# A change to a kernel

A Trainium2 kernel in raw Bass. Each change is traced through the code before it is run; then its result is given, and at the end why.

## The inputs

From the reference program:

~~~python
kernel_name = 'mk_gnn_preln_d4_gnn_r16_9e0f8b'
~~~

The reference program's inputs, by name, type and shape:

~~~text
x: float32 [6250, 96]
src: int32 [100000]
dst: int32 [100000]
L0_gnn_qW: float32 [96, 96]
L0_gnn_kW: float32 [96, 96]
L0_gnn_vW: float32 [96, 96]
L1_gnn_W: float32 [96, 96]
L1_gnn_b: float32 [96]
L3_gnn_W1: float32 [96, 96]
L3_gnn_b1: float32 [96]
L3_gnn_W2: float32 [96, 96]
L3_gnn_b2: float32 [96]
~~~

## The kernel

This version passes the check below. Parts that the changes do not touch are left out, as marked.

~~~python
from contextlib import ExitStack
import concourse.bass as bass
from concourse import mybir
ALU = mybir.AluOpType
ACT = mybir.ActivationFunctionType
AX = mybir.AxisListType
F32, F16, BF16, F8 = mybir.dt.float32, mybir.dt.float16, mybir.dt.bfloat16, mybir.dt.float8e4
I32, U16, U8 = mybir.dt.int32, mybir.dt.uint16, mybir.dt.uint8
P = 128
NODES, EDGES, D, HEADS = 6250, 100000, 96, 4
DH = D // HEADS
TILES = -(-NODES // P)
LAST = NODES - (TILES - 1) * P
GROUP = 2 * P
GROUPS = -(-NODES // GROUP)
WIDE = GROUPS * GROUP
PAIRS = (TILES + 1) // 2
BTILES = 2 * PAIRS
RUN = 36
TWOS_RUN = RUN // 2
# ... lines 21 to 26 left out
CHUNKS = GROUPS // CHUNK
CP = 2 * CHUNKS
HIGH_D, LOW_D = 8, 16
# ... lines 30 to 32 left out
BANK = 4
UP = -(-GROUPS // BANK)
HOMES = 5
AV = D + HEADS + 1
RING = 7
BODIES = TILES // RING
# ... lines 39 to 48 left out
STEPS, ALPHA, BETA = 10, 0.1, 0.9
THETA = BETA ** STEPS + ALPHA * sum(BETA ** i for i in range(STEPS))
class Sig:
    def __init__(self, k, name, start=0):
        self.sem = k.top.enter_context(k.nc.semaphore(name))
        self.base = start
        if start:
            k.pe.sem_inc(self.sem, start)
        k.sigs.append(self)
    def at(self, n):
        return self.base + n
class Again(Sig):
    def __init__(self, k, old, n):
        self.sem, self.base = old.sem, n
        k.sigs.append(self)
class Beat(Sig):
    def __init__(self, k, name, per, primed=True):
        super().__init__(k, name, per if primed else 0)
        self.per = per
    def at(self, X, e):
        return X * self.per + (e + 1 + self.base)
class Kernel:
    def __init__(self, nc, top):
        self.nc, self.top, self.sigs = nc, top, []
        self.v, self.a, self.pe, self.pool, self.sp = nc.vector, nc.scalar, nc.tensor, nc.gpsimd, nc.sync
    def sig(self, name, start=0):
        return Sig(self, name, start)
    def buf(self, ctx, name, shape, dt):
        return ctx.enter_context(self.nc.sbuf_tensor(name, shape, dt))
    def bank(self, ctx, name, dt=F32):
        return ctx.enter_context(self.nc.psum_tensor(name, [P, 2048 // mybir.dt.size(dt)], dt))
    def settle(self, eng):
        eng.sem_inc(self.spare.sem, 1)
def over(ap, n):
    return ap.unsqueeze(2).to_broadcast([ap.shape[0], ap.shape[1], n])
# ... lines 84 to 87 left out
def tiles_of(b):
    return slice(b * RING, (b + 1) * RING)
def signals(k):
# ... lines 91 to 94 left out
    k.ln_x, k.ln_sum, k.ln_mean, k.ln_cen, k.ln_sq, k.ln_var, k.ln_vare, k.ln_std, k.ln_rstd, k.ln_h = (
        k.sig(x) for x in ("ln_x", "ln_sum", "ln_mean", "ln_cen", "ln_sq", "ln_var", "ln_vare", "ln_std", "ln_rstd",
                           "ln_h"))
# ... lines 98 to 104 left out
    k.bt, k.val, k.counted, k.before, k.same, k.prod, k.ranked, k.rank, k.hot_r, k.placed, k.slots_out = (
        k.sig(x) for x in ("bt", "val", "counted", "before", "same", "prod", "ranked", "rank", "hot_r", "placed",
                           "slots_out"))
    k.codes, k.decoded, k.planes = k.sig("codes"), k.sig("decoded"), k.sig("planes")
    k.base1, k.full_s, k.full_ps, k.filled_s = (k.sig(x) for x in ("base1", "full_s", "full_ps", "filled_s"))
    attention_signals(k)
    k.most_s, k.most_ps, k.verdict = (k.sig(x) for x in ("most_s", "most_ps", "verdict"))
# ... lines 112 to 117 stand in the diff
        pool.iota(k.dpid[:], [[P, 2]], base=FIRST_D, channel_multiplier=1, allow_small_or_imprecise_dtypes=True)
        pool.iota(k.count1[:], [[1, P]], base=1, channel_multiplier=0,
                  allow_small_or_imprecise_dtypes=True).then_inc(k.const_raw.sem, 1)
        pool.wait_ge(k.const_raw.sem, k.const_raw.at(1))
        pool.affine_select(out=k.ident[:], in_=k.ident[:], compare_op=ALU.not_equal, fill=1.0, base=0,
# ... lines 123 to 125 left out
    def vector():
        v.memset(k.X[:, TILES - 1, :], 0.0).then_inc(k.x_zero.sem, 1)
        for i in range(2):
            v.memset(k.aT[i][D:D + 1, :], 1.0)
        v.wait_ge(k.consts.sem, k.consts.at(1))
        v.tensor_copy(k.identb[:], k.ident[:]).then_inc(k.ident_b.sem, 1)
    def sync():
        sp.dma_start(k.dall[:], dst_in.rearrange("(p e) -> p e", p=SCAN)).then_inc(k.dall_in.sem, 16)
        sp.dma_start(k.X[:, 0:TILES - 1, :],
                     x_in[0:NODES - LAST, :].rearrange("(k p) f -> p k f", p=P)).then_inc(k.x_in.sem, 16)
    def scalar():
        a.wait_ge(k.x_zero.sem, k.x_zero.at(1))
        a.dma_start(k.X[0:LAST, TILES - 1, :], x_in[NODES - LAST:NODES, :]).then_inc(k.x_in.sem, 16)
        qw, kw, vw, w1, b1, w31, b31, w32, b32 = ws
        for i, w in enumerate((qw, kw, vw)):
            a.dma_start(k.wq[:, i * D:(i + 1) * D], w).then_inc(k.params_in.sem, 16)
        for b_, w, bias in zip(k.wl, (w1, w31, w32), (b1, b31, b32)):
            a.dma_start(b_[0:D, :], w).then_inc(k.params_in.sem, 16)
            a.dma_start(b_[D:D + 1, :], bias.rearrange("(a n) -> a n", a=1)).then_inc(k.params_in.sem, 16)
    gpsimd(), vector(), scalar(), sync()
def load_edges(k, src_in, dst_in):
    v, a, pe, pool, sp = k.v, k.a, k.pe, k.pool, k.sp
    with ExitStack() as ctx:
# ... lines 149 to 154 left out
        norm = Norm(k)
        early = 4
        a_turn = 3
        def gpsimd():
            pool.iota(bound[:], [[GROUP, GROUPS]], base=0, channel_multiplier=0,
                      allow_small_or_imprecise_dtypes=True).then_inc(k.bound_in.sem, 1)
            for b in range(BODIES):
                pool.wait_ge(k.ln_h.sem, k.ln_h.at(b + 1))
                t = tiles_of(b)
                pool.tensor_tensor(k.X[:, t, :], k.X[:, t, :], k.H[:, t, :], ALU.add).then_inc(k.x_plus.sem, 1)
# ... lines 165 to 184 left out
        def tensor():
            pe.wait_ge(k.consts.sem, k.consts.at(1))
            pe.wait_ge(k.below.sem, k.below.at(2))
            pe.matmul(pc[0:1, 0:GROUPS], k.ones[0:SCAN, 0:1], below[:], start=True, stop=True).then_inc(k.first_ps.sem, 1)
        def load(eng, g, buf_, arr):
            at = eng.value_load(first[0:1, g:g + 1], min_val=0, max_val=EDGES - CAP)
            eng.dma_start(buf_[:, g, :], arr[bass.ds(at, CAP)].rearrange("(p r) -> p r", p=P)).then_inc(k.edges_in.sem, 16)
# ... lines 192 to 202 left out
        def sync():
            sp.wait_ge(k.first.sem, k.first.at(2))
            for g in range(GROUPS):
                load(sp, g, k.es, src_in)
        gpsimd(), vector(), tensor(), scalar(), sync()
        norm.end()
        for e in (v, a, pe, pool, sp):
            e.wait_ge(k.edges_in.sem, k.edges_in.at(32 * GROUPS))
            e.wait_ge(k.ln_h.sem, k.ln_h.at(0))
class Norm:
    def __init__(self, k):
        self.k = k
        self.mean, self.var, self.rstd = k.col
    def center(self, b):
        k, v, t = self.k, self.k.v, tiles_of(b)
        v.tensor_reduce(self.mean[:, t], k.X[:, t, :], AX.X, ALU.add).then_inc(k.ln_sum.sem, 1)
        v.wait_ge(k.ln_sum.sem, k.ln_sum.at(b + 1))
        v.tensor_scalar(self.mean[:, t], self.mean[:, t], 1.0 / D, None, ALU.mult).then_inc(k.ln_mean.sem, 1)
        v.wait_ge(k.ln_mean.sem, k.ln_mean.at(b + 1))
        v.tensor_tensor(k.H[:, t, :], k.X[:, t, :], over(self.mean[:, t], D), ALU.subtract).then_inc(k.ln_cen.sem, 1)
    def square(self, b):
        k, a, t = self.k, self.k.a, tiles_of(b)
        a.wait_ge(k.ln_cen.sem, k.ln_cen.at(b + 1))
        a.square(k.T[:, t, :], k.H[:, t, :]).then_inc(k.ln_sq.sem, 1)
    def variance(self, b):
        k, v, t = self.k, self.k.v, tiles_of(b)
        v.wait_ge(k.ln_sq.sem, k.ln_sq.at(b + 1))
        v.tensor_reduce(self.var[:, t], k.T[:, t, :], AX.X, ALU.add).then_inc(k.ln_var.sem, 1)
        v.wait_ge(k.ln_var.sem, k.ln_var.at(b + 1))
        v.tensor_scalar(self.var[:, t], self.var[:, t], 1.0 / D, EPS_LN, ALU.mult, ALU.add).then_inc(k.ln_vare.sem, 1)
    def deviation(self, b):
# ... lines 234 to 239 stand in the diff
        v.reciprocal(self.rstd[:, t], self.rstd[:, t]).then_inc(k.ln_rstd.sem, 1)
        v.wait_ge(k.ln_rstd.sem, k.ln_rstd.at(b + 1))
        v.scalar_tensor_tensor(k.H[:, t, :], k.H[:, t, :], 0.0, over(self.rstd[:, t], D),
                               ALU.max, ALU.mult).then_inc(k.ln_h.sem, 1)
    def end(self):
        k = self.k
        for s in (k.ln_sum, k.ln_mean, k.ln_cen, k.ln_sq, k.ln_var, k.ln_vare, k.ln_std, k.ln_rstd, k.ln_h):
            s.base += BODIES
def layernorm(k):
    norm = Norm(k)
    def vector():
        for turn in range(BODIES + 2):
            if turn >= 2:
                norm.scale(turn - 2)
            if 1 <= turn <= BODIES:
                norm.variance(turn - 1)
            if turn < BODIES:
                norm.center(turn)
    def scalar():
        for turn in range(BODIES + 1):
            if turn >= 1:
                norm.deviation(turn - 1)
            if turn < BODIES:
                norm.square(turn)
    vector(), scalar()
    norm.end()
class Linear:
    def __init__(self, k, ctx, name, src, w, cols, bias, finish):
        self.k, self.src, self.w, self.cols, self.finish = k, src, w, cols, finish
        self.rows_in = D + 1 if bias else D
        self.tr = [k.bank(ctx, f"{name}_tr{i}") for i in range(2)]
        self.mm = [k.bank(ctx, f"{name}_mm{i}") for i in range(4)]
# ... lines 272 to 302 left out
    def end(self):
        k = self.k
        for s, n in ((k.lin_tr, 2), (k.lin_copied, 2), (k.lin_mm, RING), (k.lin_out, RING)):
            s.base += n * BODIES
# ... lines 307 to 309 left out
        def tensor():
            lin.transposes(0)
            for i in range(BODIES):
                if i + 1 < BODIES:
                    lin.transposes(i + 1)
                lin.products(i)
# ... lines 316 to 322 left out
        def vector():
            for i in range(BODIES):
                lin.outputs(i, k.v)
# ... lines 326 to 331 left out
class Folded:
    PARTS = ((0, 4), (4, RING))
    def __init__(self, k, bank, src, w, ready, finish, second=None):
        self.k, self.bank, self.src, self.w, self.ready, self.finish = k, bank, src, w, ready, finish
        self.second = second
# ... lines 337 to 370 left out
    def output(self, b, h):
        k, n = self.k, 2 * b + h
        j0, j1 = self.PARTS[h]
        eng, finish = self.finish[b // BODIES]
# ... lines 375 to 378 left out
    def last(self):
# ... lines 380 to 385 left out
    def end(self):
        k = self.k
        for s in (k.lin_tr, k.lin_copied, k.lin_mm, k.lin_out):
            s.base += 2 * BODIES * len(self.w)
class Projection:
    PAIR = 2
    def __init__(self, k, ctx):
        self.k = k
        k.q2 = k.H[:].bitcast(F16)
        self.w2 = k.buf(ctx, "wq_squares", [D, 3 * D], F32)
        self.w = k.buf(ctx, "wq_scaled", [D, 3 * D], F32)
        self.unit = k.buf(ctx, "q_unitb", [P, 3], F32)
        self.per_unit = k.buf(ctx, "q_per_unit", [P, 3], F32)
        self.turned = k.bank(ctx, "q_turned")
        self.out = ctx.enter_context(k.nc.psum_tensor("q_out", [P, self.PAIR, 512], F32))
# ... lines 401 to 466 left out
    def high(self, g):
        k, a = self.k, self.k.a
        a.wait_ge(k.lin_mm.sem, k.lin_mm.at(g + 1))
        for of, hi, _ in self.places(g):
            x = a.activation(hi, of, ACT.Copy)
        x.then_inc(k.q_hi.sem, 1)
    def low(self, g):
        k, v = self.k, self.k.v
        v.wait_ge(k.q_hi.sem, k.q_hi.at(g + 1))
        for of, hi, lo in self.places(g):
            x = v.tensor_tensor(lo, of, hi, ALU.subtract)
        x.then_inc(k.q_lo.sem, 1)
    def end(self):
        k = self.k
        for e in (k.v, k.a, k.pe, k.pool, k.sp):
            e.wait_ge(k.q_lo.sem, k.q_lo.at(GROUPS))
            e.wait_ge(k.q_per.sem, k.q_per.at(5))
            e.wait_ge(k.kv_zero.sem, k.kv_zero.at(2))
        for s in (k.lin_tr, k.lin_copied, k.lin_mm):
            s.base += GROUPS
# ... lines 487 to 492 left out
def bucket_edges(k, projection):
    v, a, pe, pool, sp = k.v, k.a, k.pe, k.pool, k.sp
    with ExitStack() as ctx:
# ... lines 496 to 498 left out
        base = k.buf(ctx, "base", [P, GROUPS], F32)
# ... lines 500 to 508 left out
        half = TWOS_RUN // 2
        near = [k.buf(ctx, f"near{i}", [P, 2, half, RUN], BF16) for i in range(2)]
        far = [k.buf(ctx, f"far{i}", [P, 2, half, TWOS_RUN], BF16) for i in range(2)]
        before = [k.buf(ctx, f"before{i}", [P, TILES, 2], BF16) for i in range(2)]
# ... lines 513 to 523 left out
        filled, second = (k.buf(ctx, x, [P, BTILES, GROUPS], U16) for x in ("filled_slots", "second_half"))
# ... lines 525 to 584 left out
        def decode(h):
            of = slice(*parts[h])
            v.wait_ge(k.slots_out.sem, k.slots_out.at(parts[h][1]))
            bits = placed[:, :, of].bitcast(U16)
# ... lines 589 to 600 left out
        def planes(h):
            of = slice(*parts[h])
            bits = placed[:, :, of].bitcast(U16)
# ... lines 604 to 645 left out
        def gpsimd():
            pool.iota(base[:], [[GROUP, GROUPS]], base=0, channel_multiplier=0,
                      allow_small_or_imprecise_dtypes=True).then_inc(k.base1.sem, 1)
            pool.memset(tile0, 0.0).then_inc(k.base1.sem, 1)
# ... lines 650 to 763 left out
    k.rows_in = [Beat(k, f"at_rows{i}", 32, primed=False) for i in range(HOMES)]
# ... lines 765 to 771 left out
    k.q_in, k.denom, k.inverse, k.normed = (Beat(k, f"at_{x}", 2) for x in ("q_in", "denom", "inverse", "normed"))
    k.ratio, k.totalled, k.degreed = (Beat(k, f"at_{x}", 2) for x in ("ratio", "totalled", "degreed"))
    k.added, k.added2 = k.sig("added"), k.sig("added2")
    k.row_out, k.col_out = ([Beat(k, f"at_{x}{b}", n) for b in range(2)] for x, n in (("row_out", 16 * CHUNKS + 16), ("col_out", 16)))
    k.out_c = Beat(k, "at_out_c", 2 * UP)
    k.av_set = k.sig("av_set")
def attention_and_adjacency(k, ctx):
    v, a, pe, pool, sp = k.v, k.a, k.pe, k.pool, k.sp
    rows = [k.rows[:, i, :, :, :] for i in range(HOMES)]
# ... lines 781 to 792 left out
    wv = [k.buf(ctx, f"wv{i}", [P, CHUNK, AV], F32) for i in range(2)]
    rden = [k.buf(ctx, f"rden{i}", [P, HEADS], F32) for i in range(2)]
# ... lines 795 to 803 stand in the diff
    pc = [k.bank(ctx, f"pc_{i}") for i in range(2)]
    LAG, SENT, SP_LAG = 5, 7, 9
    last_tiles = TILES - 2 * (PAIRS - 1)
    last_chunks = last_tiles * CHUNKS
    def lagged(X, c, lag, first, chunks):
# ... lines 809 to 816 left out
    def load_rows(X, e):
        sp.wait_ge(k.turned.sem, k.turned.at(X, e - HOMES))
        k.settle(sp)
        load_slot_rows(k, 2 * X + e // CHUNKS, e)
    def turn_counts(X, e):
        b, u = e // CHUNKS, units(e)
        g0, g1 = u[0][1], u[-1][1] + u[-1][2]
        if e % CHUNKS == 0:
            sp.wait_ge(k.col_out[b].sem, k.col_out[b].at(X, -1))
            k.settle(sp)
        sp.wait_ge(k.out_c.sem, k.out_c.at(X, u[-1][0]))
# ... lines 828 to 835 left out
    def sync_step(X, c, first=False, chunks=CP):
# ... lines 837 to 876 left out
    def factors(X, e):
# ... lines 878 to 883 left out
        sixteen, half, place = (ss[b][:, i, :, :].unsqueeze(2) for i in range(1, 4))
        high = [P, GROUPS, HIGH_D, 2]
        low = [P, GROUPS, LOW_D // 2, 2]
# ... lines 887 to 904 left out
    def invert(X, b):
        v.wait_ge(k.denom.sem, k.denom.at(X, b))
        v.reciprocal(rden[b][:], rden[b][:]).then_inc(k.inverse.sem, 1)
    def vector_step(X, c, first=False, chunks=CP):
# ... lines 909 to 948 left out
    def gpsimd_step(X, c, first=False, chunks=CP):
# ... lines 950 to 1006 left out
    def tensor_step(X, c, first=False, chunks=CP):
# ... lines 1008 to 1023 left out
    def exponent(X, e):
# ... lines 1025 to 1027 left out
        a.activation(wv[i][:, :, D:D + HEADS], sc[i][:].rearrange("p (g h) -> p g h", h=HEADS), ACT.Exp,
                     scale=k.score_unit[:]).then_inc(k.exped.sem, 1)
# ... lines 1030 to 1046 left out
    def copy_sums(X, e):
        b = e // CHUNKS
        a.wait_ge(k.summed.sem, k.summed.at(X, e))
        a.wait_ge(k.normed.sem, k.normed.at(X, b - 2))
        a.activation(sums[b][:], pr[:, 0:AV], ACT.Copy).then_inc(k.totalled.sem, 1)
    def scalar_step(X, c, first=False, chunks=CP):
# ... lines 1053 to 1059 left out
        for x, e in lagged(X, c, 1, first, chunks):
            evacuate(x, e)
            widen(x, e)
# ... lines 1063 to 1069 stand in the diff
            for c in range(lag, CP):
# ... lines 1071 to 1079 stand in the diff
            v.memset(wv[i][:, :, AV - 1:AV], 1.0).then_inc(k.av_set.sem, 1)
        turned = HIGH_D // 2
        v.tensor_copy(highs[:, 0:turned, :], over(k.count1[:, turned - 1:HIGH_D - 1], 2)).then_inc(k.av_set.sem, 1)
# ... lines 1083 to 1144 stand in the diff
    k.w2_set, k.unit_root, k.shrunk = (k.sig(x) for x in ("w2_set", "unit_root", "shrunk"))
    k.u_set, k.exps, k.prods, k.hi, k.res, k.lo, k.hi2, k.res2, k.lo2 = (
        k.sig(x) for x in ("u_set", "exps", "prods", "hi", "res", "lo", "hi2", "res2", "lo2"))
    k.low, k.sums, k.den_ok, k.inv, k.msg = (k.sig(x) for x in ("low", "sums", "den_ok", "inv", "msg"))
    k.agg = k.sig("agg", 1)
    k.deg0, k.deg_sqrt, k.deg_rec, k.deg_end = (k.sig(x) for x in ("deg0", "deg_sqrt", "deg_rec", "deg_end"))
    k.begun, k.part = k.sig("begun"), k.sig("part")
    k.z_sum, k.uf, k.u_hi, k.u_res, k.u_ready = (k.sig(x) for x in ("z_sum", "uf", "u_hi", "u_res", "u_ready"))
    k.ended, k.scaled = k.sig("ended"), k.sig("scaled")
    k.unit, k.unit_ps, k.per_unit = (k.sig(x) for x in ("unit", "unit_ps", "per_unit"))
    k.x_out = k.sig("x_out")
def edge_signals(k):
    k.e_all, k.e_in, k.e_ix, k.e_row = (k.sig(x) for x in ("e_all", "e_in", "e_ix", "e_row"))
    k.e_rel, k.e_hot = k.sig("e_rel", 1), k.sig("e_hot", 1)
    k.e_sum, k.e_acc = k.sig("e_sum", 1), k.sig("e_acc", 1)
    k.e_qk, k.e_score, k.e_clip, k.e_exp, k.e_pub, k.e_rows, k.e_zero = (
# ... lines 1161 to 1168 stand in the diff
        g0 = RING * p + (BANK - 1) * odd
        src = k.c_d[r * RING:(r + 1) * RING, :, g0 * GROUP:(g0 + BANK) * GROUP]
        k.sp.dma_start(k.ring[r][:].rearrange("p (t e) -> p t e", t=RING),
                       src.rearrange("t p e -> p t e")).then_inc(k.ring_in[r].sem, 16)
    def loads(self, i, r0=0):
        k, sp = self.k, self.k.sp
# ... lines 1175 to 1182 left out
    def products(self, i, u_last, folded):
        k, pe, odd = self.k, self.k.pe, i % BODIES % 2
        U, ready = self.U[i // BODIES], u_last[i // BODIES]
        for r in range(RING):
# ... lines 1187 to 1197 left out
                    t.then_inc(k.done.sem, 1)
            if r < RING - 1:
# ... lines 1200 to 1205 stand in the diff
            self.loads(i, 0 if i else early)
            if ended and i >= 2:
                ended(i - 2)
        if ended:
            ended(n - 2)
            ended(n - 1)
    def tensor(self, u_last, folded):
        for i in range(len(self.U) * BODIES):
            self.products(i, u_last, folded)
        folded.last()
    def end(self):
# ... lines 1217 to 1233 stand in the diff
            return bank[:, 0:4 * D].rearrange("p (w h d) -> p w h d", w=2, h=2)
        def vector():
            v.memset(U[:, :, cols - 1:cols], 1.0).then_inc(k.u_set.sem, 1)
            product(0)
            remainders(0)
            center(1)
            norm.variance(1)
# ... lines 1241 to 1252 stand in the diff
                v.wait_ge(k.agg.sem, k.agg.at(i))
                tiles = tiles_of(i)
                for h, (j0, j1) in enumerate(Folded.PARTS):
                    for j in range(j0, j1):
                        t = RING * i + j
                        v.wait_ge(k.low.sem, k.low.at(t + 1))
                        v.tensor_tensor(dn[:, j, :, :], lo[:, j, :, :], halves(ps[j])[:, :, 0, :], ALU.add).then_inc(k.sums.sem, 1)
                        v.tensor_scalar(k.ideg[:, t:t + 1], ps[j][:, cols - 1:cols], UNIT, None, ALU.mult).then_inc(k.free.sem, 1)
                    if j1 == RING:
                        v.wait_ge(k.free.sem, k.free.at(RING * i + RING))
                        v.tensor_scalar(k.rc[:, tiles], k.ideg[:, tiles], 1.0, None, ALU.max).then_inc(k.deg0.sem, 1)
# ... lines 1264 to 1278 left out
                v.wait_ge(k.deg_sqrt.sem, k.deg_sqrt.at(i + 1))
                v.reciprocal(k.rc[:, tiles], k.rc[:, tiles]).then_inc(k.deg_rec.sem, 1)
# ... lines 1281 to 1284 left out
                norm.variance(i)
                norm.scale(i)
                v.wait_ge(k.deg_rec.sem, k.deg_rec.at(i + 1))
                begin(k, i)
# ... lines 1289 to 1295 stand in the diff
            v.scalar_tensor_tensor(Y[:, tiles_of(b), :], k.H[:, tiles_of(b), :], 0.25, k.T[:, tiles_of(b), :],
                                   ALU.mult, ALU.mult).then_inc(k.prods.sem, 1)
        def remainders(b):
            t = tiles_of(b)
            v.wait_ge(k.hi.sem, k.hi.at(b + 1))
            v.tensor_tensor(k.T[:, t, :], k.T[:, t, :], U[:, t, 0:D], ALU.subtract).then_inc(k.res.sem, 1)
            v.wait_ge(k.hi2.sem, k.hi2.at(b + 1))
            v.tensor_tensor(Y[:, t, :], Y[:, t, :], U[:, t, 2 * D:3 * D], ALU.subtract).then_inc(k.res2.sem, 1)
        def scalar():
            for b in range(BODIES):
                t = tiles_of(b)
                if b:
                    a.wait_ge(k.ln_h.sem, k.ln_h.at(b + 1))
# ... lines 1309 to 1316 stand in the diff
                a.activation(U[:, t, D:2 * D], k.T[:, t, :], ACT.Copy, scale=LO)
                a.wait_ge(k.res2.sem, k.res2.at(b + 1))
# ... lines 1319 to 1328 stand in the diff
                    a.wait_ge(k.done.sem, k.done.at(RING * i + j + 1))
                    a.activation(lo[:, j, :, :], halves(ps[j])[:, :, 1, :], ACT.Copy, scale=1.0 / LO).then_inc(k.low.sem, 1)
                tiles = tiles_of(i)
                a.wait_ge(k.deg0.sem, k.deg0.at(i + 1))
                a.sqrt(k.rc[:, tiles], k.rc[:, tiles]).then_inc(k.deg_sqrt.sem, 1)
# ... lines 1334 to 1338 left out
                a.activation(Ua[:, tiles, 0:D], k.T[:, tiles, :], ACT.Copy).then_inc(k.hi.sem, 1)
                a.wait_ge(k.res.sem, k.res.at(i + 1))
                a.activation(Ua[:, tiles, D:2 * D], k.T[:, tiles, :], ACT.Copy, scale=LO).then_inc(k.u_ready.sem, RING)
        def tensor():
            pe.wait_ge(k.u_set.sem, k.u_set.at(1))
            for i in range(BODIES):
                blocks.products(i, [k.lo2], folded)
            first_products()
        def first_products():
# ... lines 1348 to 1358 left out
            for r in range(RING - 1):
                begin_panel(r)
                for half in range(2):
                    panel(r, range(half * there // 2, (half + 1) * there // 2))
                    folded.piece(BODIES - 1, 2 * r + half - 2)
            pe.wait_ge(k.u_ready.sem, k.u_ready.at(TILES))
            for r in range(RING - 1):
                panel(r, range(there, TILES))
# ... lines 1367 to 1379 stand in the diff
        folded.end()
        blocks.end()
        for s, n in ((k.hi, 1), (k.res, 1), (k.exps, 1), (k.prods, 1), (k.hi2, 1), (k.res2, 1), (k.lo2, 1),
                     (k.low, RING), (k.sums, RING), (k.den_ok, 2), (k.inv, 2), (k.msg, 4), (k.agg, 1), (k.begun, 1),
                     (k.part, 1), (k.deg0, 1), (k.deg_sqrt, 1), (k.deg_rec, 1)):
            s.base += n * BODIES
def degree_columns(k, unit, rc_is_there=False):
    v, a = k.v, k.a
    columns = (k.g, k.dinv) if rc_is_there else (k.g, k.dinv, k.rc)
    def vector():
        v.tensor_scalar(k.g[:], k.odeg[:, 0:TILES], 1.0, None, ALU.max).then_inc(k.deg0.sem, 1)
        v.tensor_scalar(k.dinv[:], k.ideg[:], 1.0, None, ALU.add).then_inc(k.deg0.sem, 1)
        if not rc_is_there:
            v.tensor_scalar(k.rc[:], k.ideg[:], 1.0, None, ALU.max).then_inc(k.deg0.sem, 1)
        for n, t in enumerate(columns):
            v.wait_ge(k.deg_sqrt.sem, k.deg_sqrt.at(n + 1))
            v.reciprocal(t[:], t[:]).then_inc(k.deg_rec.sem, 1)
        v.wait_ge(k.deg_rec.sem, k.deg_rec.at(len(columns)))
        v.scalar_tensor_tensor(k.g[:], k.g[:], unit * BETA, k.rc[:], ALU.mult, ALU.mult)
        v.tensor_scalar(k.dinv_out[:], k.dinv[:], 1.0 / SCALE, None, ALU.mult)
        v.reciprocal(k.out[:], k.rc[:]).then_inc(k.deg_end.sem, 1)
        v.wait_ge(k.deg_end.sem, k.deg_end.at(1))
        v.tensor_scalar(k.out[:], k.out[:], 1.0 / (SCALE * THETA), None, ALU.mult).then_inc(k.deg_end.sem, 1)
        v.wait_ge(k.deg_end.sem, k.deg_end.at(2))
    def scalar():
        for n, t in enumerate(columns):
            a.wait_ge(k.deg0.sem, k.deg0.at(n + 1))
            a.sqrt(t[:], t[:]).then_inc(k.deg_sqrt.sem, 1)
# ... lines 1408 to 1426 left out
class Unit:
    def __init__(self, k, ctx, bank):
        self.k, self.bank = k, bank
        self.w2 = k.buf(ctx, "w1_squares", [D + 1, D], F32)
        self.unit = k.buf(ctx, "unit34", [P, D], F32)
        self.per_unit = k.buf(ctx, "per_unit34", [P, D], F32)
# ... lines 1433 to 1435 left out
    def sums(self):
        k, pe = self.k, self.k.pe
        pe.wait_ge(k.w2_set.sem, k.w2_set.at(1))
        pe.matmul(self.bank[:, 0:D], k.ones[0:D + 1, :], self.w2[:], start=True, stop=True).then_inc(k.unit_ps.sem, 1)
    def bound(self):
        k, v = self.k, self.k.v
        v.wait_ge(k.unit_ps.sem, k.unit_ps.at(1))
        v.tensor_scalar(self.unit[:], self.bank[:, 0:D], 1.01 * 2 * D, 1e-30, ALU.mult, ALU.max).then_inc(k.unit.sem, 1)
    def root(self):
# ... lines 1445 to 1447 left out
    def power(self):
        k, v, unit = self.k, self.k.v, self.unit
        v.wait_ge(k.unit_root.sem, k.unit_root.at(1))
        v.tensor_scalar(unit[:].bitcast(I32), unit[:].bitcast(I32), EXPONENT, None, ALU.bitwise_and).then_inc(k.unit.sem, 1)
        v.wait_ge(k.unit.sem, k.unit.at(2))
# ... lines 1453 to 1462 stand in the diff
    res = [k.buf(ctx, f"r2_{j}", [P, D], F32) for j in range(RING)]
    unit = Unit(k, ctx, bank)
    norm = Norm(k)
    last = STEPS - 1
# ... lines 1467 to 1469 left out
            sp.wait_ge(k.done.sem, k.done.at(RING * n["at"] + r + 1 - RING))
            k.settle(sp)
            sp.dma_start(k.ring[r][:, 0:WIDE], k.t_d[RING * n["body"] + r, :, :]).then_inc(k.ring_in[r].sem, 16)
    def products(n):
        for r in range(RING):
            pe.wait_ge(k.free.sem, k.free.at(RING * n["at"] + r + 1 - RING))
            pe.wait_ge(k.ring_in[r].sem, k.ring_in[r].at(16 * n["at"] + 16))
            k.settle(pe)
            w = k.ring[r][:, 0:WIDE].bitcast(F8).rearrange("p (g e h) -> p g e h", e=P, h=2)
            for t in range(TILES):
                if r == 0 and t == TILES - RING:
                    pe.wait_ge(k.u_ready.sem, k.u_ready.at(TILES * n["step"] + TILES))
# ... lines 1482 to 1512 left out
        def bodies(step, U, Un, first=0):
# ... lines 1514 to 1518 left out
        yield from bodies(0, Ua, Ub, 1 if eng in (pe, sp) else 0)
# ... lines 1520 to 1541 left out
            v.wait_ge(k.uf.sem, k.uf.at(RING * n["at"] + RING))
# ... lines 1543 to 1590 left out
    blocks = Blocks(k, ps, [Ua, Ub], 2 * D)
    folded = Folded(k, bank, k.T, k.wl[1:3], k.agg, [
# ... lines 1593 to 1637 left out
    def scalar():
        for i in range(both):
            b, t = i % BODIES, tiles_of(i % BODIES)
            for j in range(RING):
                a.wait_ge(k.free.sem, k.free.at(RING * i + j + 1 - RING))
                a.wait_ge(k.done.sem, k.done.at(RING * i + j + 1))
                a.activation(lo[:, j, :], ps[j][:, D:2 * D], ACT.Copy, scale=1.0 / LO).then_inc(k.low.sem, 1)
# ... lines 1645 to 1648 left out
            if i < BODIES:
                a.wait_ge(k.shrunk.sem, k.shrunk.at(b + 1))
                a.activation(Ub[:, t, 0:D], k.T[:, t, :], ACT.Copy).then_inc(k.hi2.sem, 1)
                a.wait_ge(k.res2.sem, k.res2.at(b + 1))
                a.activation(Ub[:, t, D:2 * D], k.T[:, t, :], ACT.Copy, scale=LO).then_inc(k.lo2.sem, 1)
    def store(i):
# ... lines 1655 to 1658 left out
        for j0, j1 in parts:
            t0, t1 = RING * b + j0, min(RING * b + j1, TILES - 1)
            sp.wait_ge(k.lin_out.sem, k.lin_out.at(2 * i + (1 if j1 < RING else 2)))
            sp.dma_start(out[t0 * P:t1 * P, :].rearrange("(k p) f -> p k f", p=P), k.X[:, t0:t1, :]).then_inc(k.x_out.sem, 16)
    def store_last():
        a.wait_ge(k.lin_out.sem, k.lin_out.at(2 * both))
        a.dma_start(out[NODES - LAST:NODES, :], k.X[0:LAST, TILES - 1, :]).then_inc(k.x_out.sem, 16)
# ... lines 1666 to 1672 stand in the diff
    sp.dma_start(out[0:NODES - LAST, :].rearrange("(k p) f -> p k f", p=P),
                 k.X[:, 0:TILES - 1, :]).then_inc(k.x_out.sem, 16)
    sp.dma_start(out[NODES - LAST:NODES, :], k.X[0:LAST, TILES - 1, :]).then_inc(k.x_out.sem, 16)
# ... lines 1676 to 1687 stand in the diff
        self.src = k.buf(ctx, "e_src", [SCAN, COLS], I32)
        self.dst = k.buf(ctx, "e_dst", [SCAN, COLS], I32)
        self.ix = k.buf(ctx, "e_ixb", [SCAN, 2], I32)
# ... lines 1691 to 1699 left out
        self.ps = k.bank(ctx, "e_ps")
# ... lines 1701 to 1718 left out
    def sum(self, loads, key, width, attend=False):
# ... lines 1720 to 1769 left out
        def scalar():
            with a.Fori(0, COLS) as e:
                a.wait_ge(k.e_clip.sem, k.e_clip.at(e + 1))
                a.activation(self.msg[:, D:D + HEADS], self.sc[:], ACT.Exp).then_inc(k.e_exp.sem, 1)
# ... lines 1774 to 1790 left out
            s.base += per * COLS
        for e in (v, a, pe, pool, k.sp):
# ... lines 1793 to 1802 stand in the diff
    sp.dma_start(k.X[:, 0:TILES - 1, :],
                 x_in[0:NODES - LAST, :].rearrange("(k p) f -> p k f", p=P)).then_inc(k.x_in.sem, 16)
# ... lines 1805 to 1808 left out
    v.wait_ge(k.ln_h.sem, k.ln_h.at(0))
    v.tensor_tensor(k.X[:], k.X[:], k.H[:], ALU.add).then_inc(k.x_plus.sem, 1)
# ... lines 1811 to 1819 left out
    with ExitStack() as ctx:
        E = Edges(k, ctx, src_in, dst_in)
        wide = E.wide
        def step(ins, n=1):
# ... lines 1824 to 1877 left out
        for name, w, eng, finish in (("e_l3a", k.wl[1], a, relu_to_h), ("e_l3b", k.wl[2], v, relu_add_to_x)):
# ... lines 1879 to 1887 left out
def gnn(nc, x_in, src_in, dst_in, qw, kw, vw, w1, b1, w31, b31, w32, b32, out):
    with ExitStack() as top:
# ... lines 1890 to 1893 left out
        v, a, pe, pool, sp = k.v, k.a, k.pe, k.pool, k.sp
# ... lines 1895 to 1898 left out
        k.X = k.buf(top, "X", [P, TILES, D], F32)
        k.H = k.buf(top, "H", [P, TILES, D], F32)
        k.R = k.buf(top, "T", [P, BTILES, D], F32)
        k.T = k.R[:, 0:TILES, :]
        k.ident = k.buf(top, "ident", [P, P], F32)
        k.identb = k.buf(top, "identb", [P, P], BF16)
        k.count1 = k.buf(top, "count1", [P, P], BF16)
        k.pid = k.buf(top, "pid", [P, 2], F32)
        k.dpid = k.buf(top, "dpid", [P, 2], F32)
        k.tri = k.buf(top, "tri", [P, P], BF16)
        k.ones = k.buf(top, "ones", [P, P], F32)
# ... lines 1910 to 1915 stand in the diff
        k.filled = k.buf(top, "filled", [1, 1], F32)
        k.col = [k.buf(top, f"col{i}", [P, TILES], F32) for i in range(3)]
        k.aT = [k.buf(top, f"aT{i}", [P, RING * P], F32) for i in range(2)]
        k.wq = k.buf(top, "wq", [D, 3 * D], F32)
        k.wl = [k.buf(top, f"wl{i}", [D + 1, D], F32) for i in range(3)]
        with ExitStack() as ctx:
# ... lines 1922 to 1928 left out
            with ExitStack() as c2:
# ... lines 1930 to 1934 left out
                for e in (v, a, pe, pool, sp):
                    e.wait_ge(k.params_in.sem, k.params_in.at(16 * 9))
# ... lines 1937 to 1951 stand in the diff
_OUTS = [((NODES, D), "float32")]
# ... lines 1953 to 1967 left out
~~~

## The check

Each version is built for the chip and then run in the instruction-level simulator with its race detector on. The run must end, and the outputs must be finite and agree with the reference within bounds. A version can fail by a data race, a semaphore race, a deadlock, NaN or inf, wrong values, a read of memory that it has not written, or a refusal by the build. The simulator fills memory that was never written with NaN and refuses most reads of bytes that still belong to an earlier tile.

## Change 1, to the kernel above

~~~diff
--- before.py
+++ after.py
@@ -112,6 +112,7 @@
 def constants_and_loads(k, x_in, dst_in, ws):
     v, a, pool, sp = k.v, k.a, k.pool, k.sp
     def gpsimd():
+        pool.memset(k.root[:], -0.5)
         pool.memset(k.ones[:], 1.0)
         pool.memset(k.ident[:], 0.0)
         pool.iota(k.pid[:], [[P, 2]], base=1, channel_multiplier=1, allow_small_or_imprecise_dtypes=True)
@@ -234,6 +235,16 @@
         k, a, t = self.k, self.k.a, tiles_of(b)
         a.wait_ge(k.ln_vare.sem, k.ln_vare.at(b + 1))
         a.sqrt(self.rstd[:, t], self.var[:, t]).then_inc(k.ln_std.sem, 1)
+    def power(self, b):
+        k, pool, t = self.k, self.k.pool, tiles_of(b)
+        pool.wait_ge(k.ln_vare.sem, k.ln_vare.at(b + 1))
+        k.settle(pool)
+        pool.tensor_tensor(self.rstd[:, t], self.var[:, t], k.root[:], ALU.pow).then_inc(k.ln_rstd.sem, 1)
+    def shrink(self, b):
+        k, v, t = self.k, self.k.v, tiles_of(b)
+        v.wait_ge(k.ln_rstd.sem, k.ln_rstd.at(b + 1))
+        v.scalar_tensor_tensor(k.H[:, t, :], k.H[:, t, :], 0.0, over(self.rstd[:, t], D),
+                               ALU.max, ALU.mult).then_inc(k.ln_h.sem, 1)
     def scale(self, b):
         k, v, t = self.k, self.k.v, tiles_of(b)
         v.wait_ge(k.ln_std.sem, k.ln_std.at(b + 1))
@@ -795,9 +806,7 @@
     sums = [k.buf(ctx, f"sums{i}", [P, AV], F32) for i in range(2)]
     row = [k.buf(ctx, f"row_{i}", [P, GROUPS, P], U16) for i in range(2)]
     col = [k.buf(ctx, f"col_{i}", [P, GROUPS, P], U16) for i in range(2)]
-    rowsum = k.buf(ctx, "rowsum", [P, TILES * UP], F32)
-    bits = rowsum[:].bitcast(I32)
-    most = k.buf(ctx, "most", [P, 2], F32)
+    rowsum = k.rowsum
     pr = k.bank(ctx, "pr")
     pq = [k.bank(ctx, f"pq{i}") for i in range(2)]
     pk = [k.bank(ctx, f"pk{i}") for i in range(3)]
@@ -1063,7 +1072,7 @@
         for x, e in lagged(X, c, 0, first, chunks):
             if e % CHUNKS == 0:
                 copy_q(x, e // CHUNKS)
-    def paired(eng, step, lag=LAG, meanwhile=None):
+    def paired(eng, step, lag=LAG, meanwhile=None, until=None):
         for c in range(lag):
             step(0, c, first=True)
         with eng.Fori(0, PAIRS - 1) as X:
@@ -1071,9 +1080,9 @@
                 step(X, c)
             for c in range(lag):
                 step(X + 1, c)
-        for c in range(lag, last_chunks + lag + 1):
+        for c in range(lag, until or last_chunks + lag + 1):
             step(PAIRS - 1, c, chunks=last_chunks)
-            if meanwhile and c == last_chunks + 1:
+            if meanwhile and c == last_chunks:
                 meanwhile()
     def vector():
         for i in range(2):
@@ -1083,62 +1092,72 @@
         v.tensor_scalar(highs[:, turned:, :], over(k.count1[:, 0:turned], 2), 1.0, None, ALU.subtract).then_inc(k.av_set.sem, 1)
         v.tensor_scalar(flat(lows[:]), k.count1[:, 0:LOW_D], 1.0, None, ALU.subtract).then_inc(k.av_set.sem, 1)
         v.wait_ge(k.av_set.sem, k.av_set.at(5))
-        paired(v, vector_step, meanwhile=first_norm)
-        v.wait_ge(k.out_c.sem, k.out_c.at(PAIRS - 1, last_tiles * UP - 1))
-        v.tensor_copy(bits, rowsum[:]).then_inc(k.most_s.sem, 1)
+        paired(v, vector_step, meanwhile=first_norm, until=last_chunks + 2)
+        norm.variance(0)
+        norm.shrink(0)
+        invert(PAIRS - 1, 0)
+    def first_norm():
+        add_rows(k, 0)
+        norm.center(0)
+    def gpsimd():
+        paired(pool, gpsimd_step, until=last_chunks + 3)
+        norm.power(0)
+        for c in range(last_chunks + 3, last_chunks + LAG + 1):
+            gpsimd_step(PAIRS - 1, c, chunks=last_chunks)
+    def scalar():
+        paired(a, scalar_step, meanwhile=lambda: norm.square(0))
+        a.wait_ge(k.ln_h.sem, k.ln_h.at(1))
+        a.activation(k.T[:, tiles_of(0), :], k.H[:, tiles_of(0), :], ACT.Exp).then_inc(k.exps.sem, 1)
+    norm = Norm(k)
+    vector(), gpsimd(), paired(pe, tensor_step), scalar(), paired(sp, sync_step, SP_LAG)
+    sp.wait_ge(k.normed.sem, k.normed.at(PAIRS - 1, last_tiles - 1))
+    for e in (v, sp):
+        for h in range(HOMES):
+            e.wait_ge(k.rows_in[h].sem, k.rows_in[h].at(PAIRS - 1, 31 if h < SP_LAG - HOMES else 15))
+def add_rows(k, b):
+    v, t, last = k.v, tiles_of(b), RING * b + RING - 1
+    v.wait_ge(k.normed.sem, k.normed.at(last // 2, last % 2))
+    v.tensor_tensor(k.X[:, t, :], k.X[:, t, :], k.R[:, t, :], ALU.add).then_inc(k.added.sem, 1)
+    v.wait_ge(k.added.sem, k.added.at(b + 1))
+def stored(k, eng):
+    for b in range(2):
+        eng.wait_ge(k.col_out[b].sem, k.col_out[b].at(PAIRS - 1 - b, 15))
+class Verdict:
+    def __init__(self, k, bank):
+        self.k, self.bank = k, bank
+    def fullest(self):
+        k, v, most = self.k, self.k.v, self.k.most2
+        bits = k.rowsum[:].bitcast(I32)
+        v.wait_ge(k.out_c.sem, k.out_c.at(PAIRS - 1, UP - 1))
+        v.tensor_copy(bits, k.rowsum[:]).then_inc(k.most_s.sem, 1)
         v.tensor_scalar(k.filled[:], k.filled[:], float(EDGES), None, ALU.is_equal).then_inc(k.most_s.sem, 1)
         v.wait_ge(k.most_s.sem, k.most_s.at(2))
         v.tensor_scalar(bits, bits, NIBBLES, None, ALU.bitwise_and).then_inc(k.most_s.sem, 1)
         v.wait_ge(k.most_s.sem, k.most_s.at(3))
         v.tensor_reduce(most[:, 0:1], bits, AX.X, ALU.max).then_inc(k.most_s.sem, 1)
-        v.wait_ge(k.degreed.sem, k.degreed.at(PAIRS - 1, last_tiles - 1))
+        v.wait_ge(k.degreed.sem, k.degreed.at(PAIRS - 1, 0))
         v.tensor_reduce(most[:, 1:2], k.odeg[:, 0:TILES], AX.X, ALU.max).then_inc(k.most_s.sem, 1)
         v.wait_ge(k.most_s.sem, k.most_s.at(5))
         v.tensor_scalar(most[:, 1:2], most[:, 1:2], FULLEST, None, ALU.is_gt).then_inc(k.most_s.sem, 1)
         v.wait_ge(k.most_s.sem, k.most_s.at(6))
         v.tensor_tensor(k.most[:], most[:, 0:1], most[:, 1:2], ALU.max).then_inc(k.most_s.sem, 1)
-        norm.variance(0)
-        norm.scale(0)
-    def first_norm():
-        t = tiles_of(0)
-        v.wait_ge(k.normed.sem, k.normed.at((RING - 1) // 2, (RING - 1) % 2))
-        v.tensor_tensor(k.X[:, t, :], k.X[:, t, :], k.R[:, t, :], ALU.add).then_inc(k.added.sem, 1)
-        v.wait_ge(k.added.sem, k.added.at(1))
-        norm.center(0)
-    def gpsimd():
-        paired(pool, gpsimd_step)
-        pool.wait_ge(k.normed.sem, k.normed.at(PAIRS - 1, last_tiles - 1))
-        for b in range(1, BODIES):
-            t = tiles_of(b)
-            pool.tensor_tensor(k.X[:, t, :], k.X[:, t, :], k.R[:, t, :], ALU.add).then_inc(k.added2.sem, 1)
-    def scalar():
-        paired(a, scalar_step, meanwhile=lambda: norm.square(0))
-        norm.deviation(0)
-        a.wait_ge(k.ln_h.sem, k.ln_h.at(1))
-        a.activation(k.T[:, tiles_of(0), :], k.H[:, tiles_of(0), :], ACT.Exp).then_inc(k.exps.sem, 1)
-    norm = Norm(k)
-    vector(), gpsimd(), paired(pe, tensor_step), scalar(), paired(sp, sync_step, SP_LAG)
-    for e in (v, a, pe, pool, sp):
-        for b in range(2):
-            e.wait_ge(k.col_out[b].sem, k.col_out[b].at(PAIRS - 1 if b < last_tiles else PAIRS - 2, 15))
-        e.wait_ge(k.normed.sem, k.normed.at(PAIRS - 1, last_tiles - 1))
-        e.wait_ge(k.most_s.sem, k.most_s.at(7))
-def verdict(k):
-    v, pe = k.v, k.pe
-    with ExitStack() as ctx:
-        pf = k.bank(ctx, "pf")
-        high = k.buf(ctx, "highest", [1, 1], F32)
-        fits = k.fits
-        pe.matmul(pf[0:1, 0:P], k.most[:], k.ident[:], start=True, stop=True).then_inc(k.most_ps.sem, 1)
+    def turn(self):
+        k, pe = self.k, self.k.pe
+        pe.wait_ge(k.most_s.sem, k.most_s.at(7))
+        pe.matmul(self.bank[0:1, 0:P], k.most[:], k.ident[:], start=True, stop=True).then_inc(k.most_ps.sem, 1)
+    def judge(self):
+        k, v, high = self.k, self.k.v, self.k.highest
         v.wait_ge(k.most_ps.sem, k.most_ps.at(1))
-        v.tensor_reduce(high[:], pf[0:1, 0:P], AX.X, ALU.max).then_inc(k.verdict.sem, 1)
+        v.tensor_reduce(high[:], self.bank[0:1, 0:P], AX.X, ALU.max).then_inc(k.verdict.sem, 1)
         v.wait_ge(k.verdict.sem, k.verdict.at(1))
         v.tensor_scalar(high[:], high[:], 0.5, None, ALU.is_le).then_inc(k.verdict.sem, 1)
         v.wait_ge(k.verdict.sem, k.verdict.at(2))
-        v.tensor_tensor(fits[:], k.filled[:], high[:], ALU.mult).then_inc(k.verdict.sem, 1)
-        for e in (v, k.a, pe, k.pool, k.sp):
+        v.tensor_tensor(k.fits[:], k.filled[:], high[:], ALU.mult).then_inc(k.verdict.sem, 1)
+    def load(self):
+        k = self.k
+        for e in (k.v, k.a, k.pe, k.pool, k.sp):
             e.wait_ge(k.verdict.sem, k.verdict.at(3))
-        return k.nc.values_load(fits[0:1, 0:1], min_val=0, max_val=1)
+        return k.nc.values_load(k.fits[0:1, 0:1], min_val=0, max_val=1)
 def dense_signals(k):
     k.ring_in = [k.sig(f"ring{r}") for r in range(RING)]
     k.used, k.free, k.done = k.sig("used", RING - 1), k.sig("free", RING), k.sig("done", RING)
@@ -1161,8 +1180,8 @@
         Again(k, s, n) for s, n in ((k.bound_in, 1), (k.q_root, 1), (k.first_ps, 1), (k.q_unit_ps, 1), (k.dall_in, 16),
                                  (k.first, 2), (k.base1, 2)))
 class Blocks:
-    def __init__(self, k, ps, U, cols):
-        self.k, self.ps, self.U, self.cols = k, ps, U, cols
+    def __init__(self, k, ps, U, cols, verdict=None):
+        self.k, self.ps, self.U, self.cols, self.verdict = k, ps, U, cols, verdict
     @staticmethod
     def load(k, i, r):
         p, odd = i % BODIES // 2, i % BODIES % 2
@@ -1200,6 +1219,10 @@
                 t.then_inc(k.used.sem, 1)
             if i:
                 folded.piece(i - 1, r)
+            elif self.verdict and r == RING - 3:
+                self.verdict.turn()
+            elif self.verdict and r == RING - 1:
+                pe.wait_ge(k.verdict.sem, k.verdict.at(1))
     def sync(self, ended=None, early=0):
         n = len(self.U) * BODIES
         for i in range(n):
@@ -1217,17 +1240,18 @@
         k = self.k
         for s, n in [(x, 16) for x in k.ring_in] + [(k.used, RING - 1), (k.free, RING), (k.done, RING)]:
             s.base += n * len(self.U) * BODIES
-def softmax_dense(k, ps, bank, Y, Ua):
+def softmax_dense(k, ps, bank, low, Y, Ua):
     v, a, pe = k.v, k.a, k.pe
     with ExitStack() as ctx:
         cols = 4 * D + 1
-        U = k.buf(ctx, "u1", [P, TILES, cols], F16)
+        U = low[:, 0:2 * TILES * cols].bitcast(F16).rearrange("p (t c) -> p t c", c=cols)
+        verdict = Verdict(k, bank)
         lo = k.buf(ctx, "lo1", [P, RING, 2, D], F32)
         dn = k.buf(ctx, "dn1", [P, RING, 2, D], F32)
         e = k.buf(ctx, "e1", [P, RING, D], F32)
         inv = k.buf(ctx, "inv1", [P, RING, D], F32)
         norm = Norm(k)
-        blocks = Blocks(k, ps, [U], cols)
+        blocks = Blocks(k, ps, [U], cols, verdict)
         folded = Folded(k, bank, k.T, k.wl[0:1], k.agg,
                         [(v, lambda t, out: v.tensor_tensor(k.X[:, t, :], out, k.X[:, t, :], ALU.add))])
         def halves(bank):
@@ -1241,12 +1265,17 @@
             for b in range(1, BODIES):
                 if b + 1 < BODIES:
                     center(b + 1)
-                norm.scale(b)
+                norm.shrink(b)
                 if b + 1 < BODIES:
                     norm.variance(b + 1)
                 product(b)
                 remainders(b)
+                if b == 3:
+                    verdict.fullest()
+            verdict.judge()
+            stored(k, v)
             norm.end()
+            k.ln_std.base -= BODIES
             k.hi.base += BODIES
             k.res.base += BODIES
             for i in range(BODIES):
@@ -1289,7 +1318,7 @@
                 v.wait_ge(k.hi.sem, k.hi.at(i + 1))
                 v.tensor_tensor(k.T[:, tiles, :], k.T[:, tiles, :], Ua[:, tiles, 0:D], ALU.subtract).then_inc(k.res.sem, 1)
         def center(b):
-            v.wait_ge(k.added2.sem, k.added2.at(b))
+            add_rows(k, b)
             norm.center(b)
         def product(b):
             v.wait_ge(k.exps.sem, k.exps.at(b + 1))
@@ -1309,8 +1338,6 @@
                     a.activation(k.T[:, t, :], k.H[:, t, :], ACT.Exp).then_inc(k.exps.sem, 1)
                 a.wait_ge(k.exps.sem, k.exps.at(b + 1))
                 a.activation(U[:, t, 0:D], k.T[:, t, :], ACT.Copy).then_inc(k.hi.sem, 1)
-                if 1 <= b < BODIES - 1:
-                    norm.deviation(b + 1)
                 a.wait_ge(k.prods.sem, k.prods.at(b + 1))
                 a.activation(U[:, t, 2 * D:3 * D], Y[:, t, :], ACT.Copy).then_inc(k.hi2.sem, 1)
                 a.wait_ge(k.res.sem, k.res.at(b + 1))
@@ -1319,10 +1346,13 @@
                 a.activation(U[:, t, 3 * D:4 * D], Y[:, t, :], ACT.Copy, scale=LO).then_inc(k.lo2.sem, 1)
                 if b == 0:
                     norm.square(1)
-                    norm.deviation(1)
                 if b < BODIES - 2:
                     norm.square(b + 2)
+        def powers():
+            for b in range(1, BODIES):
+                norm.power(b)
         def scalar_sums():
+            stored(k, a)
             for i in range(BODIES):
                 for j in range(RING):
                     a.wait_ge(k.free.sem, k.free.at(RING * i + j + 1 - RING))
@@ -1367,13 +1397,14 @@
             begin_panel(RING - 1)
             panel(RING - 1, range(TILES))
         def first_loads():
+            stored(k, k.sp)
             for r in range(RING):
                 if r == RING - 1:
                     k.sp.wait_ge(k.done.sem, k.done.at(RING * BODIES))
                 else:
                     k.sp.wait_ge(k.used.sem, k.used.at((RING - 1) * (BODIES - 1) + r + 1))
                 k.sp.dma_start(k.ring[r][:, 0:WIDE], k.t_d[r, :, :]).then_inc(k.ring_in[r].sem, 16)
-        scalar(), vector(), scalar_sums(), tensor(), blocks.sync(early=1), first_loads()
+        scalar(), powers(), vector(), scalar_sums(), tensor(), blocks.sync(early=1), first_loads()
         for x in (v, a, k.pool):
             x.wait_ge(k.u_ready.sem, k.u_ready.at(TILES))
         norm.end()
@@ -1453,10 +1484,11 @@
         v.tensor_scalar(unit[:], unit[:], 1.0 / TOP, None, ALU.mult).then_inc(k.unit.sem, 1)
         v.wait_ge(k.unit.sem, k.unit.at(3))
         v.reciprocal(self.per_unit[:], unit[:]).then_inc(k.per_unit.sem, 1)
-def appnp_and_convolutions(k, ctx, ps, bank, Ua, out):
+def appnp_and_convolutions(k, ctx, ps, bank, low, Ua, out):
     v, a, pe, sp = k.v, k.a, k.pe, k.sp
-    Ub = k.buf(ctx, "u2b", [P, TILES, 2 * D], F16)
-    UD = k.buf(ctx, "ud", [P, TILES, D], F32)
+    half = TILES * D * 4
+    Ub = low[:, 0:half].bitcast(F16).rearrange("p (t d) -> p t d", d=2 * D)
+    UD = low[:, half:2 * half].bitcast(F32).rearrange("p (t d) -> p t d", d=D)
     lo = k.buf(ctx, "lo2", [P, RING, D], F32)
     z = k.buf(ctx, "z2", [P, RING, D], F32)
     uf = [k.buf(ctx, f"uf2_{j}", [P, D], F32) for j in range(RING)]
@@ -1666,7 +1698,11 @@
     vector(), scalar(), store_last()
     blocks.tensor([k.lo, k.lo2], folded)
     blocks.sync(store)
-    sp.wait_ge(k.x_out.sem, k.x_out.at(16 * (BODIES + 2)))
+    norm.end()
+    folded.end()
+    for s, n in ((k.ended, BODIES), (k.ln_x, BODIES), (k.deg0, 2), (k.deg_sqrt, 2), (k.deg_rec, 2), (k.deg_end, 2),
+                 (k.x_out, 16 * (BODIES + 2))):
+        s.base += n
 def store_x(k, out):
     sp = k.sp
     sp.wait_ge(k.lin_out.sem, k.lin_out.at(0))
@@ -1676,12 +1712,14 @@
     sp.wait_ge(k.x_out.sem, k.x_out.at(32))
 def dense_layers(k, out):
     with ExitStack() as ctx:
+        low = k.buf(ctx, "u1", [P, 4 * -(-TILES * (4 * D + 1) // 2)], U8)
+        Y = k.buf(ctx, "y1", [P, TILES, D], F32)
         k.ring += [k.buf(ctx, f"ring_{r}", [P, SLOT], U8) for r in range(1, RING)]
-        Y = k.buf(ctx, "y1", [P, TILES, D], F32)
         Ua = Y[:].bitcast(F16)
-        ps, bank = [k.bank(ctx, f"sum_{j}") for j in range(RING)], k.bank(ctx, "l")
-        softmax_dense(k, ps, bank, Y, Ua)
-        appnp_and_convolutions(k, ctx, ps, bank, Ua, out)
+        bank, ps = k.bank(ctx, "l"), [k.bank(ctx, f"sum_{j}") for j in range(RING)]
+        softmax_dense(k, ps, bank, low, Y, Ua)
+        appnp_and_convolutions(k, ctx, ps, bank, low, Ua, out)
+        return Verdict(k, bank).load()
 class Edges:
     def __init__(self, k, ctx, src_in, dst_in):
         self.k = k
@@ -1793,10 +1831,8 @@
             e.wait_ge(k.e_acc.sem, k.e_acc.at(0))
 def general_layers(k, x_in, src_in, dst_in, out):
     v, a, sp = k.v, k.a, k.sp
-    for s in (k.ln_sum, k.ln_mean, k.ln_cen, k.ln_sq, k.ln_var, k.ln_vare, k.ln_std, k.ln_rstd, k.ln_h):
-        s.base += 1
-    for e in (v, sp):
-        e.wait_ge(k.added2.sem, k.added2.at(BODIES - 1))
+    for e in (v, a, k.pe, k.pool, sp):
+        e.wait_ge(k.x_out.sem, k.x_out.at(0))
     q_d = k.nc.dram_tensor("e_qkv", [TILES * P, 3 * D], F32).ap()
     v.memset(k.X[:, TILES - 1, :], 0.0).then_inc(k.x_zero.sem, 1)
     sp.wait_ge(k.x_zero.sem, k.x_zero.at(2))
@@ -1910,6 +1946,9 @@
         k.odeg = k.buf(top, "odeg", [P, BTILES], F32)
         k.ideg = k.buf(top, "ideg", [P, TILES], F32)
         k.ring = [k.buf(top, "ring_0", [P, SLOT], U8)]
+        k.root = k.buf(top, "minus_half", [P, RING], F32)
+        k.rowsum = k.buf(top, "rowsum", [P, TILES * UP], F32)
+        k.most2, k.highest = k.buf(top, "most", [P, 2], F32), k.buf(top, "highest", [1, 1], F32)
         k.most = k.buf(top, "most_all", [P, 1], F32)
         k.full = k.buf(top, "full", [P, 2], F32)
         k.fits = k.buf(top, "fits", [1, 1], I32)
@@ -1937,15 +1976,11 @@
                 with ExitStack() as c3:
                     bucket_edges(k, Projection(k, c3))
             attention_and_adjacency(k, ctx)
-        dense = verdict(k)
         k.rc, k.out, k.g, k.dinv, k.dinv_out = (
             k.buf(top, x, [P, TILES], F32) for x in ("col_rc", "col_out", "col_g", "col_dinv", "col_dinv_out"))
-        before = [s.base for s in k.sigs]
-        with nc.If(dense > 0):
-            dense_layers(k, out)
-        for s, base in zip(k.sigs, before):
-            s.base = base
-        with nc.Else():
+        fits = dense_layers(k, out)
+        sp.wait_ge(k.x_out.sem, k.x_out.at(0))
+        with nc.If(fits < 1):
             general_layers(k, x_in, src_in, dst_in, out)
 _INS = ["x", "src", "dst", "L0_gnn_qW", "L0_gnn_kW", "L0_gnn_vW", "L1_gnn_W", "L1_gnn_b",
         "L3_gnn_W1", "L3_gnn_b1", "L3_gnn_W2", "L3_gnn_b2"]
~~~

### Trace

1. The main hunks, in order:
 - `constants_and_loads`: Pool memset of new `k.root` to -0.5.
 - `Norm`: `power` (Pool) and `shrink` (Vector), both through `ln_rstd`.
 - `attention_and_adjacency`: `rowsum` and `most` move to top. `paired` gains `until`, and `meanwhile` moves to `c == last_chunks`. The tails of Vector, Pool and Scalar are rewritten, the all-engine waits go, and `rows_in` waits come.
 - `add_rows`, `stored` and class `Verdict` (`most_s`, `most_ps`, `verdict`, bank `l`).
 - `Blocks.products`: PE calls `turn` at r=4 and waits on `verdict` at r=6.
 - `softmax_dense`: U lives in `low`, and `shrink`, `powers`, `judge` and `stored` are used.
 - `appnp_and_convolutions`: Ub and UD live in `low`; bases are raised at the end.
 - `dense_layers`: new allocation order. `gnn`: dense always runs, general only if `fits < 1`.

2. Constants. TILES=49, PAIRS=25, BODIES=7, GROUPS=25, UP=7, last_tiles=1. From `UP - 1`, the old index `last_tiles * UP - 1` is 6, the same as the new one. `degreed.at(PAIRS - 1, 0)` is also unchanged. `stored` waits for X=24 at b=0 and X=23 at b=1, equal to the old PAIRS-1 / PAIRS-2 choice.

3. Is `k.root` written before `power`? The Pool memset precedes `pool.wait_ge(k.const_raw.sem, ...)` and all later Pool work. It covers partitions 0..127, and each core reads its own partitions. The shape [128,7] equals `var[:, t]`. Operands are in SBUF, so Pool may read them. The Trainium skill does not say whether Pool takes `pow`, and nothing printed forbids it. The value is (var+eps)^-0.5, what sqrt plus reciprocal gave.

4. Semaphore `ln_rstd`: in `load_edges` Vector increments it 7 times and the base becomes 7. Then Pool increments, for b=0 in attention and b=1..6 in `powers()`. Vector waits on each in `shrink`. In the second norm Vector's `reciprocal` increments again, after Vector has seen all seven Pool increments. Pool's first increment follows `ln_vare`, which Vector issues after its own earlier ones. Two engines increment, but never unordered.

5. Semaphore `ln_std`: the first dense norm no longer increments it. `norm.end()` adds 7 and `k.ln_std.base -= BODIES` takes it back. `powers()` is called before `vector()`, so it uses the old `ln_vare` base. `scalar_sums()` is called after `vector()`, so `deviation` uses the shifted one. The counts match.

6. Tail of attention as a possible cycle. Vector runs c=5, then `add_rows(0)` waits `normed.at(3,0)`, long past, then `center(0)`. Scalar runs c=5, then `square(0)` waits `ln_cen`. Vector runs c=6, then `variance(0)`. Pool runs up to c=7, then `power(0)`. Vector does `shrink(0)` and only then `invert(24,0)`. Does Pool's step c ≤ 7 need that inverse? The step bodies are left out. `until=last_chunks + 2` stops Vector before the step that `invert` replaces, and Pool's remaining steps 8..10 follow `power(0)`, where a consumer of the inverse fits. `denom` may come before or after `power(0)` without a cycle. No printed line closes a loop.

7. Rows prefetch: sync uses lag 9, so c=0..8 of pair 24 run without `chunks=last_chunks`. Homes 0..3 get loads e=0..3 and e=5..8, that is 32 increments; home 4 gets 16. `rows_in` is unprimed, so `at(24,31)` = 800 and `at(24,15)` = 784. Both are exactly the totals, on Vector and sync.

8. Reuse of attention SBUF after the barrier goes. Vector's first write is the ones column of U in `low`. It follows `invert(24,0)`, whose `denom` comes behind the sums of the last tile, and the `rows_in` waits. Y is written after `exps`, which Scalar issues after all its attention steps. PE's bank writes follow `lo2`, behind both PSUM readers. Sync's first loads of rings 1 to 6 follow its last step and `normed.at(24,0)`. The small `lo1` and `dn1` are written by Scalar and Vector only after `stored`. Ring slots are loaded before sync's `stored`: do they lie over `col_*`? `low` is 4*9433 = 37732 bytes and Y is 18816, so the rings start at least 56548 bytes in. The sizes of the buffers ahead of `col_*` are left out, so no overlap can be shown.

9. DRAM: `c_d` is loaded by sync before `stored`. The old barrier waited `col_out`, not `row_out`, so the row stores are likely settled by something earlier than the `col` store; the lines are left out. The `t_d` reads in `first_loads` come after `stored(k, k.sp)`.

10. Views: U takes 2*49*385 = 37730 of 37732 bytes. Ub and UD take 2*18816 = 37632 bytes, with UD starting at a multiple of 4. Does Ub overwrite U while PE reads it? `u_ready` at TILES follows the last body's `done`, and Vector, Scalar and Pool wait for it before the second phase.

11. Verdict. `fullest` runs after b=3 and raises `most_s` to 7. PE at i=0 needs all of U; Vector has issued b=6 before `judge`, and Scalar completes `lo2` without it. PE reaches r=4 because `free` is primed with 7, `turn` writes bank `l`, and `judge` reads it. PE waits `verdict` 1 at r=6, before `folded.piece(0, ...)` at i=1 reuses the bank. No cycle and no bank clash. The matmul shapes [P,1] by [P,P] are the old ones. `load` waits `verdict` 3 on all engines.

12. `rowsum` and `odeg`: `fullest` waits `out_c` and `degreed` before reading, with `k.rowsum` written under the alias `rowsum`. The rest of the R rows: `add_rows(b)` waits `normed` for tile 7b+6; b=6 gives tile 48, (24,0). `square(b)` overwrites T after `ln_cen`, behind that add.

13. The end: `x_out` base rises by 16*9, the old total, so `sp.wait_ge(k.x_out.sem, k.x_out.at(0))` is the old wait. With fitting inputs `fits` is 1 and the general branch is skipped, so the dense output stands.

14. Weighing: counts, aliases and bank hand-offs close. The riskiest new access is the early write into freed attention memory (U's ones column, ring loads), closed by `denom`, `rows_in` and `normed` as far as printed. A data race there is the remaining possibility, then a cycle around `invert`. The forecast is a pass.

Verdict before the run: it passes the check (chance of passing: 68 in 100).

### Result

The version passed the check.

## Why change 1 passed

A near version failed with a data race:

~~~text
RaceCondition: Single-core race (core 0)
WRITE(y1) without proper synchronization with prior op WRITE(rows) that updates at_rows0 to 800, but this WRITE only waited on at_rows0 >= 784. The prior op is SDMA packets on HWDGE queue of SP (qSPDynamicHW) engines 0,1,2,3,4,5,6,7,8,9,10,11,12,13,14,15 (#610 on engine 0).
Prior Instruction I-8077 :  SP DMACopy out=[dt.float16@rows_set:[[6400, 128], [1, 1280]], R64[SP_bcreg0_lo:SP_bcreg0_hi]] in=[dt.float16@slot_rows_d0_set:R[SP_tmp_8075][[0, 128], [1, 1280]], R64[SP_bcreg0_lo:SP_bcreg0_hi]] queue=qSPDynamicHW mode=Copy oob_is_err=True cce_op=AluOpType.bypass single_packet=False ant_dge_precooked=True  update:S[at_rows0]+=16
[cut]
~~~

From that version to this one:

~~~diff
--- before.py
+++ after.py
@@ -1112,4 +1112,7 @@
     vector(), gpsimd(), paired(pe, tensor_step), scalar(), paired(sp, sync_step, SP_LAG)
     sp.wait_ge(k.normed.sem, k.normed.at(PAIRS - 1, last_tiles - 1))
+    for e in (v, sp):
+        for h in range(HOMES):
+            e.wait_ge(k.rows_in[h].sem, k.rows_in[h].at(PAIRS - 1, 31 if h < SP_LAG - HOMES else 15))
 def add_rows(k, b):
     v, t, last = k.v, tiles_of(b), RING * b + RING - 1
~~~

The easiest break is at the end of `attention_and_adjacency`: without further waits, `softmax_dense` would rewrite freed attention memory while SP prefetches may still be landing. The removed all-engine waits named `col_out`, `normed` and `most_s`, not `rows_in`. The change also moves `y1` ahead of the rings and drops the load and branch that stood before the dense layers, and the printed lines do not show which of these kept the old version safe.

SP runs `paired(sp, sync_step, SP_LAG)` with lag 9, and its first nine steps of pair 24 come from `step(X + 1, c)`, without the shortened `chunks`. They fit row loads for a second half that tile 48 never uses. Homes 0 to 3 then reach `rows_in[h].at(24, 31)` = 24*32 + 32 = 800; home 4 ends at 784.

The message shows the fault: `WRITE(y1)` had only waited for `at_rows0 >= 784`, while the DMA writing `rows` takes it to 800. A wait for consumed rows says nothing about this unused load. The writer of `y1` is not named; likely it is one of the `product` calls on Vector.

The added loop makes Vector and SP wait for 800 on homes 0 to 3 and 784 on home 4. Vector does so before writing U and Y, SP before its first loads of rings 1 to 6. The deciding rule, that a DMA's write must be known complete before its bytes are reused, here through its completion count, comes from the message and the Trainium skill's DMA page.

Other printed waits in front of reused memory include `denom`, `exps`, `normed` and `stored`. Scalar's first writes of U wait for `exps` and not for `rows_in`, and the printed lines do not show what lay under U.

The trace in hindsight. The forecast was right. Step 7 decided it: 800 for homes 0 to 3, 784 for home 4, and the message prints that 800 for home 0. Step 8 named the memory at risk and `rows_in` among its guards, though it did not say that, of the printed waits, only those name the unused prefetch's final count, and it left out Scalar's writes of U. The load pattern in step 7 and the place of the inverse's consumer in step 6 rested on left-out lines, as did the ring and `col_*` overlap in step 8 and the `row_out` order in step 9. The pass settles these for the simulator, along with the build's acceptance of `pow` on Pool in step 3; the chip was not run.

To carry over. When a change removes waits or moves buffers before memory is reused, count every DMA issued ahead by a lagged loop, including loads no one consumes, and check that the new writer is ordered after all of them, for example by a wait for the final total of each semaphore.
